# A change to a kernel

A Trainium2 kernel in raw Bass. Each change is traced through the code before it is run; then its result is given, and at the end why.

## The inputs

The reference program's inputs, by name, type and shape:

~~~text
x: float32 [32, 32, 256]
itok_B_1_198: int32 [32]
itok_Bx257_0_4111: int32 [32, 257]
itok_B_37_3939: int32 [32]
L0_cond_weights: float32 [200, 32, 32]
L1_cond_Wq: float32 [256, 256]
L1_cond_Wk: float32 [128, 256]
L1_cond_Wv: float32 [128, 256]
L1_cond_Wo: float32 [256, 256]
L1_cond_q_norm_scale: float32 [32]
L1_cond_k_norm_scale: float32 [32]
L1_cond_k_blocks: float32 [4112, 4, 16, 32]
L1_cond_v_blocks: float32 [4112, 4, 16, 32]
~~~

## The kernel

This version passes the check below. Parts that the changes do not touch are left out, as marked.

~~~python
from contextlib import ExitStack
import numpy as np
import concourse.bass as bass
from concourse import mybir
P = 128
B, C, T = 32, 32, 256
S = 200
H, G, HD = 8, 4, 32
H2 = H // G
BLOCK, WINDOW, NBLK = 16, 128, 257
NPHYS = 16 * NBLK
THETA, EPS = 10000.0, 1e-06
SCALE = 256.0 ** -0.5
QB = P // C
NQ = B // QB
ROWS = B * C
QUAD = 32
MS = WINDOW // BLOCK
EN = 3
PART = 4
NE = EN * B
# ... lines 22 to 28 stand in the diff
BROW = BLOCK * KV
BIG = 8192.0
NOWHERE = 65536.0
# ... lines 32 to 42 left out
def two_pi_parts():
    parts, rest = [], 2 * np.pi
    for _ in range(2):
        scale = 2.0 ** (11 - np.floor(np.log2(rest)))
# ... lines 47 to 87 left out
def constants():
    where, width = const_slices()
    c = np.zeros((P, width), np.float32)
    p = np.arange(P)
# ... lines 92 to 97 stand in the diff
    c[:B, where["pick_j"]] = (np.arange(B)[:, None] // QB == np.arange(NQ)[None, :])
    c[:B, where["pick_b"]] = np.eye(B)
    holds = p % QB == 0
# ... lines 101 to 107 left out
    half = HD // 2
    c[:, where["inv_freq"]] = np.float32(1) / np.float32(THETA) ** (np.arange(half, dtype=np.float32) / half)
    c[:, where["quarter"]] = 0.25
# ... lines 111 to 117 stand in the diff
    c[:, where["unit_t"]] = p[:, None] % C
    c[:, where["ident"]] = np.eye(P)
# ... lines 120 to 135 stand in the diff
            return ctx.enter_context(nc.sbuf_tensor(name, shape, dt))
        def sem(name):
            return ctx.enter_context(nc.semaphore(name))
        cst = sb("cst", [P, width - SPREAD_COLS])
        at_cst = {name: slice(w.start - SPREAD_COLS, w.stop - SPREAD_COLS) for name, w in where.items()}
        def const(name, rows=slice(0, P)):
            return cst[rows, at_cst[name]]
# ... lines 143 to 150 left out
        x_sb = sb("x_sb", [P, NQ, T])
        wqkv_sb = sb("wqkv_sb", [P, 2, 512])
        wo_sb = sb("wo_sb", [P, 2, T])
        nscale = sb("nscale", [P, 2, HD])
        wcd = sb("wcd", [P, NQ, C])
# ... lines 156 to 160 left out
        blk_i = sb("blk_i", [P, 3], I32)
        blk_f = sb("blk_f", [P, 3])
        KVm = sb("KVm", [P, 2, BROW])
        KVt = sb("KVt", [P, BROW])
# ... lines 165 to 172 left out
        kvr_f = sb("kvr_f", [P, 2, B])
        follows = sb("follows", [P, NE])
        reach_of = sb("reach_of", [P, 2, B, EN])
        entry_diag = sb("entry_diag", [P, NE])
# ... lines 177 to 180 left out
        idx_rep = sb("idx_rep", [P, 3], I32)
# ... lines 182 to 190 left out
        lo = sb("lo", [P, UNITS])
        hi = sb("hi", [P, UNITS])
        first_key = sb("first_key", [P, UNITS])
        middle = sb("middle", [P, UNITS])
        reach = sb("reach", [P, UNITS])
        mask = sb("mask", [P, UNITS, KEYS], BF16)
        away = mask[:, :, :].bitcast(F16)
        posf = sb("posf", [P, NQ])
        ang = sb("ang", [P, 2, NQ, HD // 2])
# ... lines 200 to 205 left out
        x1 = sb("x1", [P, NQ, T])
        xT = sb("xT", [P, NQ, 2, P])
# ... lines 208 to 211 left out
        warm = sb("warm", [P, 1])
        newkv = sb("newkv", [P, NQ, KV])
        q_cos = xT[:, :, :, :].rearrange("p j f r -> p j (f r)")
        q_sin = sb("q_sin", [P, NQ, H * HD])
# ... lines 216 to 221 stand in the diff
        nmax = sb("nmax", [P, UNITS, G])
        esum = sb("esum", [P, UNITS, G])
        rsum = sb("rsum", [P, UNITS, G])
        Pm = sb("Pm", [P, 3, G, KEYS])
        Pt = sb("Pt", [P, 2, G, 2, 64])
        PT2 = sb("PT2", [P, 2, G, P])
        def reused(t, at, shape):
            flat = t.rearrange("p b h t -> p (b h t)") if len(t.shape) == 4 else t
            n = int(np.prod(shape))
            names = "abc"[:len(shape)]
            return flat[:, at:at + n].rearrange(f"p ({' '.join(names)}) -> p {' '.join(names)}",
                                                **dict(zip(names, shape)))
        PT1 = reused(newkv[:, :, :].rearrange("p j n -> p (j n)"), 0, (2, G, P))
        oT = reused(newkv[:, :, :].rearrange("p j n -> p (j n)"), 2 * G * P, (2, H2, P))
        spread = KT[0:B, 6:10, :].rearrange("p b k -> p (b k)")[:, 0:SPREAD_COLS]
        spread_kv, spread_j, pick_kv = spread[:, 0:3 * P], spread[:, 3 * P:4 * P], spread[:, 4 * P:4 * P + NQ + B]
# ... lines 238 to 245 stand in the diff
        def two_tiles(i):
            return bank[i][:, :].rearrange("p (j n) -> p j n", j=2)
        ps_slots = (bank[4][:, 0:1], bank[5][:, 0:2])
# ... lines 249 to 254 left out
        ps_PT1, ps_PT2 = bank[4], bank[5]
        ps_oT = bank[6][:, 0:2 * P]
        ps_y = bank[7][:, 0:T]
# ... lines 258 to 264 stand in the diff
        slots_done = sem("slots_done")
        slots_ps = sem("slots_ps")
        pos_ps = sem("pos_ps")
# ... lines 268 to 270 left out
        blk_tail_here = sem("blk_tail_here")
        blk_main_here = sem("blk_main_here")
        tails_here = sem("tails_here")
        mains_here = [sem(f"mains_here{h}") for h in range(2)]
        tails_stored = sem("tails_stored")
        new_stored = sem("new_stored")
        tails_again = sem("tails_again")
        mains_again = [sem(f"mains_again{h}") for h in range(2)]
# ... lines 279 to 284 left out
        pos_done = sem("pos_done")
        turns_done = sem("turns_done")
        trig_arg = sem("trig_arg")
        trig_done = sem("trig_done")
# ... lines 289 to 294 stand in the diff
        rows_ps = sem("rows_ps")
        rows_taken = sem("rows_taken")
        idx_rep_done = sem("idx_rep_done")
        idx_dest_done = sem("idx_dest_done")
        xT_ps = sem("xT_ps")
# ... lines 300 to 307 stand in the diff
        tails_zero = sem("tails_zero")
        lengths_taken = sem("lengths_taken")
        kv_ps = sem("kv_ps")
# ... lines 311 to 313 left out
        newk_done = sem("newk_done")
        newv_done = sem("newv_done")
        qp_ps = sem("qp_ps")
# ... lines 317 to 320 left out
        qrow_done = sem("qrow_done")
        x1_ps = sem("x1_ps")
        x1_done = sem("x1_done")
# ... lines 324 to 346 left out
        def half(g):
            return slice(HALF * g, HALF * (g + 1))
        wqkv_rows = w_qkv.rearrange("(k p) n -> p k n", p=P)
# ... lines 350 to 356 stand in the diff
                                                                     SECOND_CONSTS))
        KT_ORDER = (0, 1, 2, 3, 8, 9, 10, 11, 4, 5, 6, 7)
        KT_ACT = KT_ORDER[0::2]
        def key_bank(n):
            return bank[n % 4 + (4 if n >= 8 else 0)]
        def copy_keys(copy, n):
            o = BLOCK // 4 * (n % 4)
            if 4 <= n < 8:
                return copy(KT[:, :, WINDOW:].rearrange("p b (e o) -> p b e o", o=BLOCK)[:, :, :, o:o + 4],
                            key_bank(n)[:, :].rearrange("p (o b e) -> p b e o", o=4, e=PART)[:, :, 0:EN, :])
# ... lines 367 to 372 stand in the diff
            x_rows = x.rearrange("(j p) f -> p j f", p=P)
            sp.dma_start(kv_col[:, :], kv_len.rearrange("(b a) -> b a", a=1)).then_inc(l_kvcol, 16)
# ... lines 375 to 389 stand in the diff
                    sp.wait_ge(mains_again[q // (NQ // 2)], 16)
                for b in range(QB * q, QB * (q + 1)):
                    at = MS * (b % BH)
# ... lines 393 to 412 stand in the diff
                sp.wait_ge(y_done, q + 1)
                sp.dma_start(out_rows[:, q, :], x1[:, q, :]).then_inc(y_stored, 16)
            sp.wait_ge(y_stored, 16 * NQ)
        @block.gpsimd
        def _(pool):
            def pick(i):
                return bass.IndirectOffsetOnAxis(ap=i, axis=0)
            nc.gpsimd.memset(wsel, 0.0).then_inc(wsel_zero, 1)
            nc.gpsimd.memset(blk_i[:, 2:3], int(BIG)).then_inc(tails_zero, 1)
            nc.gpsimd.memset(ones[:, :], 1.0).then_inc(ones_done, 1)
            nc.gpsimd.memset(KVt[:, :].rearrange("p (o f) -> p o f", f=KV)[:, :, 0:G * HD], 0.0).then_inc(tails_zero, 1)
            nc.gpsimd.memset(reach_of[:, 0, :, 0:2], float(BLOCK)).then_inc(ones_done, 1)
            nc.gpsimd.memset(reach_of[:, 0, :, 2], 0.0).then_inc(ones_done, 1)
            nc.gpsimd.memset(reach_of[:, 1, :, :], 0.0).then_inc(ones_done, 1)
            pool.wait_ge(tails_zero, 2)
            pool.wait_ge(idx_table_done, 1)
            pool.indirect_dma_start(blk_i[:, 2:3], None, table_cells, pick(idx_table[:, 2:3]),
                                    bounds_check=B * (NBLK + 1) - 1, oob_is_err=False).then_inc(blk_tail_here, 16)
            pool.wait_ge(wsel_zero, 1)
            pool.wait_ge(cond_done, 1)
            pool.indirect_dma_start(wsel, None, cond_w, pick(cond_at[:, 0:1]),
                                    bounds_check=S - 1, oob_is_err=False).then_inc(wsel_here, 16)
            def main_cells(h):
                pool.indirect_dma_start(blk_i[:, h:h + 1], None, table_cells, pick(idx_table[:, h:h + 1]),
                                        bounds_check=B * (NBLK + 1) - 1, oob_is_err=False).then_inc(blk_main_here, 16)
            def mains(h):
                pool.indirect_dma_start(KVm[:, h, :], None, cache_blocks, pick(blk_i[:, h:h + 1]),
                                        bounds_check=NPHYS - 1, oob_is_err=False).then_inc(mains_here[h], 16)
            pool.wait_ge(blk_tail_here, 16)
            pool.indirect_dma_start(KVt[:, :], None, cache_blocks, pick(blk_i[:, 2:3]),
                                    bounds_check=NPHYS - 1, oob_is_err=False).then_inc(tails_here, 16)
# ... lines 444 to 484 stand in the diff
                                        inverse.to_broadcast([P, G, TAIL]), ALU.mult).then_inc(tail_norm_done, 1)
        @block.scalar
        def _(act):
            act.dma_start(cond_col[:, :], cond.rearrange("(b a) -> b a", a=1)).then_inc(l_condcol, 16)
            act.dma_start(cst[:, 0:first - lead], consts[:, lead:first]).then_inc(l_cst1, 16)
            act.dma_start(cst[:, first - lead:after_ident - lead], consts[:, first:after_ident]).then_inc(l_ident, 16)
            act.dma_start(cst[:, after_ident - lead:second - lead], consts[:, after_ident:second]).then_inc(l_cst2, 16)
            act_steps = [0]
            def act_step(ins):
                act_steps[0] += 1
# ... lines 495 to 518 stand in the diff
            nc.scalar.activation(turns[:, :, :, :], turns[:, :, :, :], ACT.Identity, bias=minus
# ... lines 520 to 529 stand in the diff
                                     two_tiles(k)[:, :, 0:G * HD].rearrange("p j (h d) -> p j h d", d=HD),
                                     ACT.Square).then_inc(k_sq_done, 1)
                nc.scalar.copy(newkv[:, 2 * k:2 * k + 2, G * HD:], two_tiles(k)[:, :, G * HD:]
                               ).then_inc(newv_done, 1)
            def key_norms(k):
# ... lines 535 to 588 stand in the diff
                    src = slice(QUAD * i, QUAD * (i + 1))
# ... lines 590 to 595 stand in the diff
            for n in KT_ACT:
                place_keys(n)
            def exps(u):
# ... lines 599 to 606 left out
            def copy_pt2(q):
# ... lines 608 to 610 left out
                nc.scalar.copy(PT2[:, q % 2, :, :].rearrange("p g m -> p (g m)"), ps_PT2[:, :]).then_inc(pt2_done, 1)
            def copy_ot(q):
# ... lines 613 to 615 left out
                nc.scalar.copy(oT[:, q % 2, :, :].rearrange("p h (i t) -> p i h t", i=QB),
                               ps_oT.rearrange("p (i h t) -> p i h t", i=QB, h=H2)).then_inc(ot_done, 1)
# ... lines 618 to 625 left out
        def _(dve):
            steps = [0]
            def step(ins):
                steps[0] += 1
                ins.then_inc(dve_own, 1)
            def sync():
                dve.wait_ge(dve_own, steps[0])
            def link(ins):
                step(ins)
                sync()
# ... lines 636 to 640 left out
            nc.vector.tensor_scalar(kv_picked[:, :], pick_kv, kv_f[:, 0:1], None, ALU.mult).then_inc(slots_done, 1)
# ... lines 642 to 644 left out
            for n, of in enumerate((slice(2, 3), slice(0, 2))):
# ... lines 646 to 650 left out
                if n == 1:
                    nc.vector.tensor_tensor(cond_at[:, :], ps_cond, const("cond_base"), ALU.add).then_inc(cond_done, 1)
            dve.wait_ge(pos_ps, 1)
            nc.vector.tensor_scalar(posf[:, :], ps_pos, const("row_t"), None, ALU.add).then_inc(pos_done, 1)
            step(nc.vector.tensor_copy(kvj_i[:, :], ps_pos))
# ... lines 656 to 661 stand in the diff
            step(nc.vector.tensor_scalar(blk_no[:, 0, :], pos_i[:, :], 4, None, ALU.arith_shift_right))
            link(nc.vector.tensor_scalar(blk_no[:, 1, :], kvj_i[:, :], 4, None, ALU.arith_shift_right))
            link(nc.vector.tensor_scalar(kvr_i[:, 1, :], kvr_i[:, 1, :], 4, None, ALU.arith_shift_right))
# ... lines 665 to 669 left out
            step(nc.vector.tensor_scalar(follows[:, :], const("entry_no"), const("entry"), None, ALU.is_gt))
            step(nc.vector.tensor_scalar(reach_of[:, 0, :, 0], kvr_f[:, 0, :], -1.0, float(BLOCK), ALU.mult, ALU.add))
            step(nc.vector.tensor_copy(reach_of[:, 1, :, 2], kvr_f[:, 0, :]))
            step(nc.vector.tensor_tensor(
# ... lines 674 to 700 stand in the diff
            nc.vector.tensor_tensor(
                wcd[:, :, :], turned[:, 0:C:QB, :],
# ... lines 703 to 708 stand in the diff
            link(nc.vector.tensor_scalar(ang[:, 1, :, :], ang[:, 1, :, :], PI / 2, None, ALU.add))
            nc.vector.tensor_scalar(ang[:, :, :, :], ang[:, :, :, :], PI, -PI, ALU.min, ALU.max).then_inc(trig_arg, 1)
            dve.wait_ge(entry_ps, 1)
# ... lines 712 to 742 left out
            def rotate_keys(k):
                dve.wait_ge(newv_done, k + 1)
                src = two_tiles(k)[:, :, 0:G * HD].rearrange("p j (h d) -> p j h d", d=HD)
                tile, tiles, at = 2 * k, slice(2 * k, 2 * k + 2), k % 2
# ... lines 747 to 751 left out
                nc.vector.tensor_reduce(ssk[:, tiles, :], sqk[:, tiles, :, :], X, ALU.add).then_inc(k_ss_done, 1)
# ... lines 753 to 755 left out
                link(nc.vector.reciprocal(ssk[:, tiles, :], ssk[:, tiles, :]))
                nc.vector.tensor_tensor(
                    newkv[:, tiles, 0:G * HD].rearrange("p j (h d) -> p j h d", d=HD), rk1[:, at, :, :, :],
# ... lines 759 to 764 stand in the diff
                e_hot[:, :, :].rearrange("p (a j) e -> p a j e", a=1).to_broadcast([P, 3, NQ, EN]), ALU.mult
            ).then_inc(rows_taken, 1)
            dve.wait_ge(rows_taken, 1)
# ... lines 768 to 775 left out
            nc.vector.scalar_tensor_tensor(idx_dest[:, :], lost[:, 0, :], -float(BLOCK), dest_f[:, :],
                                           ALU.add, ALU.add).then_inc(idx_dest_done, 1)
# ... lines 778 to 788 left out
            nc.vector.scalar_tensor_tensor(idx_rep[:, 0:2], rep_of[:, :], -1.0, no_rep[:, :],
                                           ALU.add, ALU.add).then_inc(idx_rep_done, 1)
# ... lines 791 to 793 left out
            for k in range(NQ // 2):
                dve.wait_ge(q_sq_done, k + 1)
                src = two_tiles(4 + k).rearrange("p j (h d) -> p j h d", d=HD)
                nc.vector.tensor_tensor(heads(q_cos, k), src, table(cosw, 0, 2 * k, 0, HD, H), ALU.mult
                                        ).then_inc(qrow_done, 1)
                nc.vector.tensor_tensor(heads(q_sin, k)[:, :, :, 0:nh], src[:, :, :, nh:],
                                        table(sinw, 0, 2 * k, 0, nh, H), ALU.mult).then_inc(qrow_done, 1)
                nc.vector.tensor_tensor(heads(q_sin, k)[:, :, :, nh:], src[:, :, :, 0:nh],
                                        table(sinw, 0, 2 * k, nh, nh, H), ALU.mult).then_inc(qrow_done, 1)
            for g in range(2):
                nc.vector.tensor_reduce(ssq[:, half(g), :], sqq[:, half(g), :, :], X, ALU.add).then_inc(q_ss_done, 1)
            for u in range(UNITS):
                dve.wait_ge(away_done, u + 1)
                nc.vector.tensor_scalar(mask[:, u, :], away[:, u, :], reach[:, u:u + 1], MASKED,
                                        ALU.is_gt, ALU.mult).then_inc(mask_done, 1)
            dve.wait_ge(q_rms_done, 2 * QB)
# ... lines 810 to 814 left out
            def masked(u):
                if u == 0:
                    dve.wait_ge(mask_done, UNITS)
# ... lines 818 to 834 left out
            def finish_y(q):
                dve.wait_ge(y_ps, q + 1)
                if q == 0:
                    dve.wait_ge(x1_done, NQ // 2)
                nc.vector.tensor_tensor(x1[:, q, :], ps_y, x1[:, q, :], ALU.add).then_inc(y_done, 1)
# ... lines 840 to 849 left out
        def _(pe):
            def x_columns(k):
                for j in range(2):
                    for f in range(2):
# ... lines 854 to 881 stand in the diff
                last = nc.tensor.matmul(ps_slots[0][:, :] if k == 2 else ps_slots[1][:, k:k + 1],
                                        spread_kv[:, P * k:P * (k + 1)], slot_f[:, :],
                                        start=(k != 1), stop=(k == 2), skip_group_check=True)
                if k == 2:
                    last.then_inc(slots_ps, 1)
# ... lines 887 to 895 left out
            pe.wait_ge(l_x[0], 16)
            x_columns(0)
            x_columns(1)
# ... lines 899 to 944 stand in the diff
                            last = nc.tensor.matmul(bank[4 + k][:, 256 * h + P * j:256 * h + P * (j + 1)],
# ... lines 946 to 958 stand in the diff
                    keys = slice((o + k) * KV, (o + k) * KV + G * HD)
                    if 4 <= n < 8:
                        last = nc.tensor.transpose(key_bank(n)[:, P * k:P * (k + 1)], KVt[:, keys], ident)
                    else:
                        last = nc.tensor.transpose(key_bank(n)[:, P * k:P * (k + 1)], KVm[:, n // 8, keys], ident)
                last.then_inc(kt_ps, 1)
            for n in KT_ORDER:
                if n in (0, 8):
                    pe.wait_ge(mains_here[n // 8], 16)
                    pe.wait_ge(mains_again[n // 8], 16)
                if n < 4:
                    pe.wait_ge(x1_done, n + 1)
                if n >= 8:
                    pe.wait_ge(qt_done, n - 7)
                if n == 4:
                    pe.wait_ge(tails_again, 16)
# ... lines 975 to 979 left out
            def scores(u):
# ... lines 981 to 983 left out
                for par in range(2):
                    b = 2 * u + par
                    for g in range(G):
                        if u >= 1 and par == 0:
                            pe.wait_ge(masked_done, G * (u - 1) + g + 1)
                        rows = slice(QUAD * g, QUAD * (g + 1))
                        last = nc.tensor.matmul(ps_S[g][64 * par:64 * (par + 1), 0:KEYS],
                                                QT[rows, b, :, :].rearrange("p h t -> p (h t)"), KT[rows, b, :],
                                                start=True, stop=True, skip_group_check=True)
                        if par == 1:
                            last.then_inc(s_ps[g], 1)
            def p_columns(u):
# ... lines 996 to 998 left out
                for g in range(G):
                    last = nc.tensor.transpose(ps_PT1[:, P * g:P * (g + 1)], Pm[:, u % 3, g, 0:WINDOW], ident)
                last.then_inc(pt1_ps, 1)
            def p_tail_columns(q):
# ... lines 1003 to 1005 left out
                for g in range(G):
                    last = nc.tensor.transpose(ps_PT2[:, P * g:P * (g + 1)], Pt[:, q % 2, g, :, :].rearrange("p u k -> p (u k)"), ident)
                last.then_inc(pt2_ps, 1)
            def values(u):
                if u % 2 == 0:
                    pe.wait_ge(values_here[u // 2], 16 * QB)
# ... lines 1012 to 1021 left out
                last.then_inc(ot_ps, 1)
            def tail_part(q):
# ... lines 1024 to 1034 left out
                last.then_inc(quad_ps, 1)
# ... lines 1036 to 1066 left out
    mask_left, mask_band = mask_constants()
# ... lines 1068 to 1088 left out
    new_rows = nc.dram_tensor("new_rows", (ROWS, 2 * G * HD), F32, kind="Internal").ap()
# ... lines 1090 to 1093 left out
~~~

## The check

Each version is built for the chip and then run in the instruction-level simulator with its race detector on. The run must end, and the outputs must be finite and agree with the reference within bounds. A version can fail by a data race, a semaphore race, a deadlock, NaN or inf, wrong values, a read of memory that it has not written, or a refusal by the build. The simulator fills memory that was never written with NaN and refuses most reads of bytes that still belong to an earlier tile.

## Change 1, to the kernel above

~~~diff
--- before.py
+++ after.py
@@ -22,7 +22,6 @@
 KEYS = (MS + EN) * BLOCK
 TAIL = EN * BLOCK
 BH = P // MS
-Q_SUMS = 2
 UNITS = B // 2
 HALF = 4
 KV = 2 * G * HD
@@ -92,6 +91,7 @@
     tail_batch, tail_at = p // PART, p % PART
     real = tail_at < EN
     entry = EN * tail_batch + np.minimum(tail_at, EN - 1)
+    place = PART * tail_batch + np.minimum(tail_at, EN - 1)
     batch_at = np.stack([p // MS, BH + p // MS, tail_batch])
     c[:B, where["spread_kv"]] = (np.arange(B)[:, None, None] == batch_at[None]).reshape(B, -1)
     c[:B, where["spread_j"]] = (np.arange(B)[:, None] % QB == p[None, :] // QUAD)
@@ -111,7 +111,7 @@
     c[:, where["magic"]] = (MAGIC, -MAGIC)
     c[:, where["eps"]] = EPS
     c[:, where["eye32"]] = (p[:, None] % C == np.arange(C)[None, :])
-    c[:, where["entry"]] = entry[:, None] + 1
+    c[:, where["entry"]] = place[:, None] + 1
     c[:, where["rep_base"]] = np.where(real, -1.0, BIG)[:, None]
     c[:, where["entry_pick"]] = (entry[:, None] == np.arange(NE)[None, :]) & real[:, None]
     c[:, where["three"]] = np.arange(EN)
@@ -120,16 +120,16 @@
     c[:, where["same_i"]] = (tail_batch[:, None] % QB == p[None, :] // QUAD)
     je = np.arange(NQ * EN)
     c[:, where["pick_je"]] = (tail_batch[:, None] // QB == je[None, :] // EN) & (tail_at[:, None] == je[None, :] % EN)
-    c[:, where["entry_no"]] = np.arange(NE) + 1
+    c[:, where["entry_no"]] = PART * (np.arange(NE) // EN) + np.arange(NE) % EN + 1
     c[:, where["keys"]] = np.arange(KEYS)
     return c
 def mask_constants():
-    return np.zeros((1, 1), np.float32), np.zeros((1, 1), np.float32)
+    return np.zeros((BLOCK, 2 * B * G * HD), np.float32), np.zeros((1, 1), np.float32)
 def build(nc, x, cond, kv_len, tables_len, cond_w, w_qkv, w_o, q_scale, k_scale, kv_rows,
-          consts, mask_left, mask_band, out, new_rows, dyn_mask_dram):
+          consts, zero_rows, mask_band, out, new_rows, dyn_mask_dram):
     where, width = const_slices()
     C1, C2, C3 = two_pi_parts()
-    tail_image = nc.dram_tensor("tail_image", (NE, BROW), F32, kind="Internal").ap()
+    tail_image = nc.dram_tensor("tail_image", (P, BROW), F32, kind="Internal").ap()
     tail_values = nc.dram_tensor("tail_values", (B, TAIL, G * HD), F32, kind="Internal").ap()
     with ExitStack() as ctx:
         def sb(name, shape, dt=F32):
@@ -216,6 +216,7 @@
         q_scale_rows = sb("q_scale_rows", [P, UNITS, G])
         V1 = sb("V1", [P, B, G * HD])
         V2 = sb("V2", [P, B, G * HD])
+        bd = V1[:, B - NQ:, :]
         KT = sb("KT", [P, B, KEYS])
         QT = sb("QT", [P, B, H2, C])
         Sm = sb("Sm", [P, 2, G, KEYS])
@@ -238,8 +239,8 @@
         spread_cond = spread[:, 4 * P + NQ + B:]
         wsel = KT[:, 0:6, :].rearrange("p b k -> p (b k)")[:, 0:C * C]
         turned = KT[:, 10:16, :].rearrange("p b k -> p (b k)")[:, 0:C * C].rearrange("c (r d) -> c r d", r=C)
-        kv_plain = KT[:, 16:28, :].rearrange("p b k -> p (b k)")[:, 0:NQ * KV].rearrange("p (j n) -> p j n", j=NQ)
-        q_plain = QT[:, :, :, :].rearrange("p b h t -> p (b h t)").rearrange("p (j n) -> p j n", j=NQ)
+        kv_plain = KT[:, 16:28, :].rearrange("p b k -> p (b k)")[:, 0:QB * KV].rearrange("p (j n) -> p j n", j=QB)
+        x1T = reused(QT[:, :, :, :], 0, (NQ, 2, P))
         sqk = reused(Sm[:, :, :, :], 0, (NQ, G, HD))
         sqq = reused(Pm[:, :, :, :], 0, (NQ, H, HD))
         bank = [ctx.enter_context(nc.psum_tensor(f"bank{i}", [P, 512], F32)) for i in range(8)]
@@ -258,7 +259,6 @@
         l_kvcol, l_spread, l_condcol, l_cst1, l_ident, l_cst2, l_cst3, l_wq, l_wkv, l_wo, l_scale = (
             sem(n) for n in ("l_kvcol", "l_spread", "l_condcol", "l_cst1", "l_ident", "l_cst2", "l_cst3", "l_wq", "l_wkv",
                              "l_wo", "l_scale"))
-        q_sum_done = sem("q_sum_done")
         l_x = [sem(f"l_x{g}") for g in range(2)]
         wsel_here = sem("wsel_here")
         wcd_done = sem("wcd_done")
@@ -289,6 +289,7 @@
         limits_done = sem("limits_done")
         mask_done = sem("mask_done")
         pad_zero = sem("pad_zero")
+        pad_stored = sem("pad_stored")
         diag_done = sem("diag_done")
         entry_ps = sem("entry_ps")
         rows_pick_done = sem("rows_pick_done")
@@ -300,8 +301,10 @@
         xT_done = sem("xT_done")
         kv_plain_ps = sem("kv_plain_ps")
         kv_plain_done = sem("kv_plain_done")
-        q_plain_ps = sem("q_plain_ps")
-        q_plain_done = sem("q_plain_done")
+        x1T_ps = sem("x1T_ps")
+        x1T_done = sem("x1T_done")
+        bd_done = sem("bd_done")
+        ang_done = sem("ang_done")
         wsel_zero = sem("wsel_zero")
         cond_ready = sem("cond_ready")
         cond_done = sem("cond_done")
@@ -350,7 +353,6 @@
         table_cells = tables_len.rearrange("b (n a) -> (b n) a", a=1)
         cache_blocks = kv_rows.rearrange("(n o) f -> n (o f)", o=BLOCK)
         image_rows = tail_image.rearrange("n (o f) -> (n o) f", f=KV)
-        image_entries = tail_image.rearrange("(b e) f -> e b f", e=EN)
         value_entries = tail_values.rearrange("b (e o) d -> e b o d", o=BLOCK)
         sizes = list(CONST_COLS.values())
         lead, first, after_ident, second = (sum(sizes[:n]) for n in (LEAD_CONSTS, FIRST_CONSTS, IDENT_CONSTS,
@@ -367,6 +369,8 @@
             batches = slice(BH * (n // 8), BH * (n // 8 + 1))
             return copy(KT[:, batches, 0:WINDOW].rearrange("p b (s o) -> p b s o", o=BLOCK)[:, :, :, o:o + 4],
                         key_bank(n)[:, :].rearrange("p (o b s) -> p b s o", o=4, s=MS))
+        X1T_ORDER = (2, 3, 0, 1)
+        X1T_BANK = (6, 4, 5, 6)
         block = ctx.enter_context(nc.Block())
         @block.sync
         def _(sp):
@@ -375,15 +379,18 @@
             sp.dma_start(spread, consts[0:B, 0:SPREAD_COLS]).then_inc(l_spread, 16)
             sp.dma_start(x_sb[:, half(0), :], x_rows[:, half(0), :]).then_inc(l_x[0], 16)
             sp.dma_start(wqkv_sb[:, :, H * HD:], wqkv_rows[:, :, H * HD:]).then_inc(l_wkv, 16)
+            sp.dma_start(x_sb[:, half(1), :], x_rows[:, half(1), :]).then_inc(l_x[1], 16)
+            sp.wait_ge(blk_tail_here, 16)
             sp.dma_start(nscale[:, 1, :], every_partition(k_scale, HD)).then_inc(l_scale, 16)
             sp.dma_start(nscale[:, 0, :], every_partition(q_scale, HD)).then_inc(l_scale, 16)
-            sp.dma_start(x_sb[:, half(1), :], x_rows[:, half(1), :]).then_inc(l_x[1], 16)
             sp.dma_start(wqkv_sb[:, :, 0:H * HD], wqkv_rows[:, :, 0:H * HD]).then_inc(l_wq, 16)
             sp.dma_start(cst[:, second - lead:], consts[:, second:]).then_inc(l_cst3, 16)
             sp.wait_ge(tails_here, 16)
-            for e in range(EN):
-                sp.dma_start(image_entries[e], KVt[e::PART, :]).then_inc(tails_stored, 16)
+            sp.dma_start(tail_image[:, :], KVt[:, :]).then_inc(tails_stored, 16)
             sp.dma_start(wo_sb[:, :, :], w_o.rearrange("(k p) n -> p k n", p=P)).then_inc(l_wo, 16)
+            pad = zero_rows.bitcast(F32).rearrange("k (b d) -> k b d", b=B)
+            for odd in range(2):
+                sp.dma_start(V2[64 * odd + TAIL:64 * (odd + 1), :, :], pad).then_inc(pad_stored, 16)
             def place_values(q):
                 if q % (NQ // 2) == 0:
                     sp.wait_ge(mains_here[q // (NQ // 2)], 16)
@@ -393,20 +400,20 @@
                     sp.dma_start(V1[:, b, :],
                                  KVm[at:at + MS, b // BH, :].rearrange("s (o f) -> s o f", f=KV)[:, :, G * HD:]
                                  ).then_inc(values_here[q], 16)
-            place_values(0)
-            place_values(1)
             sp.wait_ge(tails_again, 16)
             for e in range(EN):
                 sp.dma_start(value_entries[e], KVt[e::PART, :].rearrange("p (o f) -> p o f", f=KV)[:, :, G * HD:]
                              ).then_inc(tail_values_stored, 16)
+            place_values(0)
             sp.wait_ge(tail_values_stored, 16 * EN)
-            sp.wait_ge(pad_zero, 2)
             for odd in range(2):
                 for par in range(2):
                     sp.dma_start(V2[64 * odd:64 * odd + TAIL, 2 * odd + par::QB, :],
                                  tail_values[2 * odd + par::QB].rearrange("q k d -> k q d")
                                  ).then_inc(tail_values_here, 16)
-            for q in range(2, NQ):
+            for q in range(1, NQ):
+                if q == 3 * NQ // 4:
+                    sp.wait_ge(x1_ps, NQ // 2)
                 place_values(q)
             out_rows = out.rearrange("(j p) f -> p j f", p=P)
             for q in range(NQ):
@@ -444,41 +451,34 @@
             pool.wait_ge(idx_table_done, 2)
             main_cells(0)
             main_cells(1)
-            nc.gpsimd.memset(Pt[:, :, :, :, :].rearrange("p s g u k -> p (s g u k)"), 0.0).then_inc(pad_zero, 1)
             pool.wait_ge(blk_main_here, 32)
             pool.wait_ge(tails_here, 16)
             for h in range(2):
                 mains(h)
-            pool.wait_ge(tails_stored, 16 * EN)
+            nc.gpsimd.memset(Pt[:, :, :, :, :].rearrange("p s g u k -> p (s g u k)"), 0.0).then_inc(pad_zero, 1)
+            pool.wait_ge(tails_stored, 16)
             pool.wait_ge(idx_dest_done, 1)
             for j in range(NQ):
                 if j % 2 == 0:
                     pool.wait_ge(newk_done, j // 2 + 1)
                     pool.wait_ge(newv_done, j // 2 + 1)
                 pool.indirect_dma_start(image_rows, pick(idx_dest[:, j:j + 1]), newkv[:, j, :], None,
-                                        bounds_check=NE * BLOCK - 1, oob_is_err=False).then_inc(new_stored, 16)
-            for k in range(Q_SUMS):
-                pool.wait_ge(qrow_done, 3 * (k + 1))
-                tiles = slice(2 * k, 2 * k + 2)
-                nc.gpsimd.tensor_tensor(q_cos[:, tiles, :], q_cos[:, tiles, :], q_sin[:, tiles, :], ALU.add
-                                        ).then_inc(q_sum_done, 1)
+                                        bounds_check=P * BLOCK - 1, oob_is_err=False).then_inc(new_stored, 16)
             pool.wait_ge(new_stored, 16 * NQ)
             pool.wait_ge(idx_rep_done, 1)
-            pool.wait_ge(mains_here[0], 16)
-            pool.indirect_dma_start(KVm[:, 0, :], None, tail_image, pick(idx_rep[:, 0:1]),
-                                    bounds_check=NE - 1, oob_is_err=False).then_inc(mains_again[0], 16)
-            pool.wait_ge(mains_here[1], 16)
-            pool.indirect_dma_start(KVm[:, 1, :], None, tail_image, pick(idx_rep[:, 1:2]),
-                                    bounds_check=NE - 1, oob_is_err=False).then_inc(mains_again[1], 16)
             pool.indirect_dma_start(KVt[:, :], None, tail_image, pick(idx_rep[:, 2:3]),
-                                    bounds_check=NE - 1, oob_is_err=False).then_inc(tails_again, 16)
+                                    bounds_check=P - 1, oob_is_err=False).then_inc(tails_again, 16)
+            for h in range(2):
+                pool.wait_ge(mains_here[h], 16)
+                pool.indirect_dma_start(KVm[:, h, :], None, tail_image, pick(idx_rep[:, h:h + 1]),
+                                        bounds_check=P - 1, oob_is_err=False).then_inc(mains_again[h], 16)
             for u in range(UNITS):
                 pool.wait_ge(rsum_done, u + 1)
                 inverse = rsum[:, u, :].rearrange("p (g a) -> p g a", a=1)
                 nc.gpsimd.tensor_tensor(Pm[:, u % 3, :, 0:WINDOW], Pm[:, u % 3, :, 0:WINDOW],
                                         inverse.to_broadcast([P, G, WINDOW]), ALU.mult).then_inc(norm_done, 1)
                 if u == 0:
-                    pool.wait_ge(pad_zero, 2)
+                    pool.wait_ge(pad_zero, 1)
                 if u >= 4 and u % 2 == 0:
                     pool.wait_ge(pt2_ps, u // 2 - 1)
                 nc.gpsimd.tensor_tensor(Pt[:, u // 2 % 2, :, u % 2, 0:TAIL], Pm[:, u % 3, :, WINDOW:],
@@ -495,24 +495,20 @@
                 ins.then_inc(act_own, 1)
             def act_sync():
                 act.wait_ge(act_own, act_steps[0])
-            nc.scalar.memzero(V2[:, :, :].rearrange("p b d -> p (b d)")).then_inc(pad_zero, 1)
+            act_step(nc.scalar.memzero(bd.rearrange("p j r -> p (j r)")))
             def place_xT(k):
                 act.wait_ge(xT_ps, k + 1)
                 nc.scalar.copy(xT[:, 2 * k:2 * k + 2, :, :].rearrange("p j f r -> p (j f r)"), bank[k][:, :]
                                ).then_inc(xT_done, 1)
             act.wait_ge(l_cst1, 16)
             plus, minus = (const("magic")[:, k:k + 1] for k in range(2))
-            act.wait_ge(pos_done, 1)
-            for j in range(NQ):
-                act_step(nc.scalar.activation(
-                    ang[:, :, j, :],
-                    const("inv_freq").rearrange("p (k f) -> p k f", k=1).to_broadcast([P, 2, HD // 2]),
-                    ACT.Copy, scale=posf[:, j:j + 1]))
+            nc.scalar.activation(warm[:, :], const("quarter"), ACT.Sin)
             place_xT(0)
-            act_sync()
+            act.wait_ge(ang_done, 1)
             act_step(nc.scalar.activation(turns[:, 1, :, :], ang[:, 1, :, :], ACT.Identity, scale=INV_2PI,
                                           bias=const("quarter")))
             act_step(nc.scalar.activation(turns[:, 0, :, :], ang[:, 0, :, :], ACT.Copy, scale=INV_2PI))
+            place_xT(1)
             act_sync()
             act_step(nc.scalar.activation(turns[:, :, :, :], turns[:, :, :, :], ACT.Identity, bias=plus))
             act_sync()
@@ -520,10 +516,17 @@
                                  ).then_inc(turns_done, 1)
             def place_kv(k):
                 act.wait_ge(kv_plain_ps, k + 1)
-                nc.scalar.copy(kv_plain[:, 2 * k:2 * k + 2, :], two_tiles(4 + k % 3)).then_inc(kv_plain_done, 1)
-            def place_q(k):
-                act.wait_ge(q_plain_ps, k + 1)
-                nc.scalar.copy(q_plain[:, 2 * k:2 * k + 2, :], two_tiles(4 + k)).then_inc(q_plain_done, 1)
+                nc.scalar.copy(kv_plain[:, 2 * k:2 * k + 2, :], two_tiles(4 + k)).then_inc(kv_plain_done, 1)
+            def spread_weights():
+                act.wait_ge(wcd_done, 1)
+                for i in range(QB):
+                    rows = slice(QUAD * i, QUAD * (i + 1))
+                    nc.scalar.copy(bd[rows, :, rows], wcd[rows, :, :]).then_inc(bd_done, 1)
+            def place_x1T(n):
+                k = X1T_ORDER[n]
+                act.wait_ge(x1T_ps, n + 1)
+                nc.scalar.copy(x1T[:, 2 * k:2 * k + 2, :, :].rearrange("p j f r -> p (j f r)"), bank[X1T_BANK[n]][:, :]
+                               ).then_inc(x1T_done, 1)
             def split_kv(k):
                 act.wait_ge(kv_ps, k + 1)
                 nc.scalar.activation(sqk[:, 2 * k:2 * k + 2, :, :],
@@ -535,54 +538,52 @@
                 act.wait_ge(k_ss_done, k + 1)
                 nc.scalar.activation(ssk[:, 2 * k:2 * k + 2, :], ssk[:, 2 * k:2 * k + 2, :], ACT.Sqrt,
                                      bias=const("eps"), scale=1.0 / HD).then_inc(k_rms_done, 1)
-            place_xT(1)
             place_kv(0)
+            place_kv(1)
+            spread_weights()
+            split_kv(0)
+            split_kv(1)
             act.wait_ge(trig_arg, 1)
             nc.scalar.activation(trig[:, :, :, :], ang[:, :, :, :], ACT.Sin).then_inc(trig_done, 1)
+            place_x1T(0)
+            place_x1T(1)
             nc.scalar.activation(warm[:, :], const("eps"), ACT.Sqrt)
-            place_kv(1)
-            split_kv(0)
-            place_xT(2)
-            place_xT(3)
-            split_kv(1)
-            act.wait_ge(limits_done, 2)
-            act.wait_ge(l_cst3, 16)
             def distances(units):
                 for u in units:
                     nc.scalar.activation(away[:, u, :], const("keys"), ACT.Abs, bias=middle[:, u:u + 1]
                                          ).then_inc(away_done, 1)
-            place_kv(2)
-            key_norms(0)
-            place_kv(3)
-            split_kv(2)
-            key_norms(1)
-            split_kv(3)
-            distances(range(0, 3))
-            key_norms(2)
-            place_q(0)
-            distances(range(3, 6))
-            key_norms(3)
-            place_q(1)
             def q_squares(k):
                 act.wait_ge(qp_ps, k + 1)
                 nc.scalar.activation(sqq[:, 2 * k:2 * k + 2, :, :],
                                      two_tiles(4 + k).rearrange("p j (h d) -> p j h d", d=HD),
                                      ACT.Square).then_inc(q_sq_done, 1)
+            split_kv(2)
+            act.wait_ge(limits_done, 2)
+            act.wait_ge(l_cst3, 16)
+            distances(range(0, 3))
+            split_kv(3)
+            key_norms(0)
+            place_x1T(2)
+            place_x1T(3)
+            key_norms(1)
+            distances(range(3, 6))
             q_squares(0)
-            place_q(2)
+            key_norms(2)
+            distances(range(6, 8))
             q_squares(1)
-            place_q(3)
+            key_norms(3)
             q_squares(2)
-            distances(range(6, 9))
+            distances(range(8, 12))
             q_squares(3)
-            distances(range(9, UNITS))
+            distances(range(12, UNITS))
+            for k in range(NQ // 2):
+                act.wait_ge(x1_ps, k + 1)
+                nc.scalar.copy(x1[:, 2 * k:2 * k + 2, :].rearrange("p j f -> p (j f)"), bank[k][:, :]
+                               ).then_inc(x1_done, 1)
             for k in range(NQ // 2):
                 act.wait_ge(qt_ps, k + 1)
                 nc.scalar.copy(QT[:, 8 * k:8 * (k + 1), :, :],
                                bank[4 + k][:, :].rearrange("p (h b t) -> p b h t", h=H2, b=8)).then_inc(qt_done, 1)
-                act.wait_ge(x1_ps, k + 1)
-                nc.scalar.copy(x1[:, 2 * k:2 * k + 2, :].rearrange("p j f -> p (j f)"), bank[k][:, :]
-                               ).then_inc(x1_done, 1)
             act.wait_ge(q_ss_done, 2)
             for i in range(QB):
                 for h in range(H2):
@@ -590,6 +591,7 @@
                     to = slice(64 * (i % 2) + QUAD * h, 64 * (i % 2) + QUAD * (h + 1))
                     nc.scalar.activation(q_scale_rows[to, i // 2:UNITS:2, :], ssq[src, :, G * h:G * (h + 1)],
                                          ACT.Sqrt, bias=const("eps", src), scale=1.0 / HD).then_inc(q_rms_done, 1)
+            nc.scalar.activation(warm[:, :], const("eps"), ACT.Exp)
             def place_keys(n):
                 act.wait_ge(kt_ps, KT_ORDER.index(n) + 1)
                 copy_keys(nc.scalar.copy, n).then_inc(kt_act, 1)
@@ -656,6 +658,11 @@
             nc.vector.tensor_copy(kvr_i[:, 1, :], ps_kv).then_inc(lengths_taken, 1)
             dve.wait_ge(lengths_taken, 1)
             dve.wait_ge(pos_done, 1)
+            nc.vector.tensor_tensor(
+                ang[:, :, :, :], const("inv_freq").rearrange("p (k j f) -> p k j f", k=1, j=1).to_broadcast(
+                    [P, 2, NQ, HD // 2]),
+                posf[:, :].rearrange("p (k j f) -> p k j f", k=1, f=1).to_broadcast([P, 2, NQ, HD // 2]), ALU.mult
+            ).then_inc(ang_done, 1)
             link(nc.vector.tensor_copy(pos_i[:, :], posf[:, :]))
             step(nc.vector.tensor_scalar(kvr_i[:, 0, :], kvr_i[:, 1, :], BLOCK - 1, None, ALU.bitwise_and))
             step(nc.vector.tensor_scalar(off_i[:, :], pos_i[:, :], BLOCK - 1, None, ALU.bitwise_and))
@@ -674,27 +681,14 @@
                 e_hot[:, :, :], own_e[:, :].rearrange("p (j a) -> p j a", a=1).to_broadcast([P, NQ, EN]),
                 const("three").rearrange("p (a e) -> p a e", a=1).to_broadcast([P, NQ, EN]), ALU.is_equal))
             sync()
+            dve.wait_ge(blk_tail_here, 16)
+            link(nc.vector.tensor_copy(blk_f[:, 2:3], blk_i[:, 2:3]))
+            nc.vector.tensor_scalar(entry_diag[:, :], const("entry_pick"), blk_f[:, 2:3], None,
+                                    ALU.mult).then_inc(diag_done, 1)
             step(nc.vector.tensor_tensor(
                 reach_of[:, :, :, :].rearrange("p w b e -> p w (b e)"),
                 reach_of[:, :, :, :].rearrange("p w b e -> p w (b e)"),
                 follows[:, :].rearrange("p (a n) -> p a n", a=1).to_broadcast([P, 2, NE]), ALU.mult))
-            for par in range(2):
-                rows = slice(64 * par, 64 * (par + 1))
-                step(nc.vector.tensor_scalar(lo[rows, :], kvr_f[rows, 0, par:B:2], const("unit_t", rows), 1.0,
-                                             ALU.add, ALU.add))
-                step(nc.vector.tensor_scalar(first_key[rows, :], kvr_f[rows, 1, par:B:2], -float(BLOCK),
-                                             float(WINDOW), ALU.mult, ALU.add))
-            sync()
-            step(nc.vector.tensor_scalar(hi[:, :], lo[:, :], float(WINDOW - 1), None, ALU.add))
-            link(nc.vector.tensor_tensor(lo[:, :], lo[:, :], first_key[:, :], ALU.max))
-            step(nc.vector.tensor_tensor(middle[:, :], hi[:, :], lo[:, :], ALU.add))
-            link(nc.vector.tensor_tensor(reach[:, :], hi[:, :], lo[:, :], ALU.subtract))
-            nc.vector.tensor_scalar(middle[:, :], middle[:, :], -0.5, None, ALU.mult).then_inc(limits_done, 1)
-            nc.vector.tensor_scalar(reach[:, :], reach[:, :], 0.5, 0.25, ALU.mult, ALU.add).then_inc(limits_done, 1)
-            dve.wait_ge(blk_tail_here, 16)
-            link(nc.vector.tensor_copy(blk_f[:, 2:3], blk_i[:, 2:3]))
-            nc.vector.tensor_scalar(entry_diag[:, :], const("entry_pick"), blk_f[:, 2:3], None,
-                                    ALU.mult).then_inc(diag_done, 1)
             dve.wait_ge(wsel_here, 16)
             link(nc.vector.transpose(turned.rearrange("c r d -> c d r"),
                                      wsel.rearrange("r (c d) -> r d c", c=C)))
@@ -703,6 +697,7 @@
                 const("eye32").rearrange("p (a d) -> p a d", a=1).to_broadcast([P, NQ, C]), ALU.add
             ).then_inc(wcd_done, 1)
             dve.wait_ge(turns_done, 1)
+            dve.wait_ge(ang_done, 1)
             for part in (C1, C2, C3):
                 link(nc.vector.scalar_tensor_tensor(ang[:, :, :, :], turns[:, :, :, :], -part, ang[:, :, :, :],
                                                     ALU.mult, ALU.add))
@@ -759,6 +754,19 @@
                     ssk[:, tiles, :].rearrange("p j (h a) -> p j h a", a=1).to_broadcast([P, 2, G, HD]), ALU.mult
                 ).then_inc(newk_done, 1)
             rotation_tables(1)
+            for par in range(2):
+                rows = slice(64 * par, 64 * (par + 1))
+                step(nc.vector.tensor_scalar(lo[rows, :], kvr_f[rows, 0, par:B:2], const("unit_t", rows), 1.0,
+                                             ALU.add, ALU.add))
+                step(nc.vector.tensor_scalar(first_key[rows, :], kvr_f[rows, 1, par:B:2], -float(BLOCK),
+                                             float(WINDOW), ALU.mult, ALU.add))
+            sync()
+            step(nc.vector.tensor_scalar(hi[:, :], lo[:, :], float(WINDOW - 1), None, ALU.add))
+            link(nc.vector.tensor_tensor(lo[:, :], lo[:, :], first_key[:, :], ALU.max))
+            step(nc.vector.tensor_tensor(middle[:, :], hi[:, :], lo[:, :], ALU.add))
+            link(nc.vector.tensor_tensor(reach[:, :], hi[:, :], lo[:, :], ALU.subtract))
+            nc.vector.tensor_scalar(middle[:, :], middle[:, :], -0.5, None, ALU.mult).then_inc(limits_done, 1)
+            nc.vector.tensor_scalar(reach[:, :], reach[:, :], 0.5, 0.25, ALU.mult, ALU.add).then_inc(limits_done, 1)
             dve.wait_ge(rows_ps, 1)
             nc.vector.tensor_tensor(
                 own_sel[:, :, :, :], ps_rows.rearrange("p (w j e) -> p w j e", w=3, e=EN),
@@ -854,28 +862,36 @@
                         last = nc.tensor.transpose(two_tiles(k)[:, j, P * f:P * (f + 1)],
                                                    x_sb[:, 2 * k + j, P * f:P * (f + 1)], ident)
                 last.then_inc(xT_ps, 1)
-            def project(k, to, columns, done):
+            def project(k, from_, to, columns, done):
                 for j in range(2):
                     for f in range(2):
-                        last = nc.tensor.matmul(to[:, j, :], xT[:, 2 * k + j, f, :], wqkv_sb[:, f, columns],
+                        last = nc.tensor.matmul(to[:, j, :], from_[:, 2 * k + j, f, :], wqkv_sb[:, f, columns],
                                                 start=(f == 0), stop=(f == 1))
                 last.then_inc(done, 1)
+            def project_plain(k):
+                pe.wait_ge(xT_done, k + 1)
+                project(k, xT, two_tiles(4 + k), slice(H * HD, 512), kv_plain_ps)
+            def mixed_columns(n):
+                k = X1T_ORDER[n]
+                for j in range(2):
+                    for f in range(2):
+                        last = nc.tensor.matmul(two_tiles(X1T_BANK[n])[:, j, P * f:P * (f + 1)],
+                                                x_sb[:, 2 * k + j, P * f:P * (f + 1)], bd[:, 2 * k + j, :],
+                                                start=True, stop=True)
+                last.then_inc(x1T_ps, 1)
             def project_kv(k):
+                pe.wait_ge(x1T_done, X1T_ORDER.index(k) + 1)
+                project(k, x1T, two_tiles(k), slice(H * HD, 512), kv_ps)
+            def mix_kv(k):
+                pe.wait_ge(kv_plain_done, k + 1)
                 pe.wait_ge(xT_done, k + 1)
-                if k == 3:
-                    pe.wait_ge(kv_plain_done, 1)
-                project(k, two_tiles(4 + k % 3), slice(H * HD, 512), kv_plain_ps)
-            def mix(k, to, plain, done):
                 for j in range(2):
                     for i in range(QB):
                         rows = slice(QUAD * i, QUAD * (i + 1))
-                        last = nc.tensor.matmul(to[rows, j, :], wcd[rows, 2 * k + j, :], plain[rows, 2 * k + j, :],
-                                                start=True, stop=True, skip_group_check=True)
-                last.then_inc(done, 1)
-            def mix_kv(k):
-                pe.wait_ge(kv_plain_done, k + 1)
-                pe.wait_ge(xT_done, k + 1)
-                mix(k, two_tiles(k), kv_plain, kv_ps)
+                        last = nc.tensor.matmul(two_tiles(k)[rows, j, :], wcd[rows, 2 * k + j, :],
+                                                kv_plain[rows, 2 * k + j, :], start=True, stop=True,
+                                                skip_group_check=True)
+                last.then_inc(kv_ps, 1)
             pe.wait_ge(l_spread, 16)
             pe.wait_ge(slots_done, 1)
             for n, k in enumerate((2, 0, 1)):
@@ -899,46 +915,48 @@
             pe.wait_ge(l_wkv, 16)
             pe.wait_ge(idx_table_done, 2)
             pe.wait_ge(cond_done, 1)
-            project_kv(0)
+            project_plain(0)
             pe.wait_ge(diag_done, 1)
             nc.tensor.matmul(ps_entry, ones[:, :], entry_diag[:, :], start=True, stop=True).then_inc(entry_ps, 1)
-            project_kv(1)
+            project_plain(1)
             pe.wait_ge(wcd_done, 1)
             mix_kv(0)
+            mix_kv(1)
+            pe.wait_ge(bd_done, QB)
             pe.wait_ge(l_x[1], 16)
-            x_columns(2)
-            x_columns(3)
-            mix_kv(1)
+            pe.wait_ge(lengths_taken, 1)
+            mixed_columns(0)
+            mixed_columns(1)
             pe.wait_ge(rows_pick_done, 1)
             pe.wait_ge(entry_taken, 1)
             nc.tensor.matmul(ps_rows, const("same_i"), row_pick[:, :, :].rearrange("p w n -> p (w n)"),
                              start=True, stop=True, skip_group_check=True).then_inc(rows_ps, 1)
-            pe.wait_ge(lengths_taken, 1)
             project_kv(2)
             project_kv(3)
-            mix_kv(2)
-            mix_kv(3)
+            mixed_columns(2)
+            mixed_columns(3)
             def project_q(k):
-                project(k, two_tiles(4 + k), slice(0, H * HD), q_plain_ps)
-            def mix_q(k):
-                pe.wait_ge(q_plain_done, k + 1)
-                mix(k, two_tiles(4 + k), q_plain, qp_ps)
+                if k < 2:
+                    pe.wait_ge(x1T_done, X1T_ORDER.index(k) + 1)
+                project(k, x1T, two_tiles(4 + k), slice(0, H * HD), qp_ps)
             pe.wait_ge(l_wq, 16)
-            pe.wait_ge(kv_plain_done, 4)
             project_q(0)
             project_q(1)
-            mix_q(0)
             project_q(2)
-            mix_q(1)
             pe.wait_ge(rows_taken, 1)
             project_q(3)
-            mix_q(2)
-            mix_q(3)
+            def x1_rows(k):
+                pe.wait_ge(newv_done, k + 1)
+                pe.wait_ge(newk_done, k + 1)
+                for j in range(2):
+                    last = nc.tensor.matmul(two_tiles(k)[:, j, :], bd[:, 2 * k + j, :], x_sb[:, 2 * k + j, :],
+                                            start=True, stop=True, skip_group_check=True)
+                last.then_inc(x1_ps, 1)
+            for k in range(NQ // 2):
+                x1_rows(k)
             def q_columns(k):
                 pe.wait_ge(qrow_done, 3 * (k + 1))
-                if k < Q_SUMS:
-                    pe.wait_ge(q_sum_done, k + 1)
-                parts = (q_cos,) if k < Q_SUMS else (q_cos, q_sin)
+                parts = (q_cos, q_sin)
                 for h in range(H2):
                     for j in range(2):
                         for part in parts:
@@ -946,13 +964,8 @@
                                                     part[:, 2 * k + j, P * h:P * (h + 1)], ident,
                                                     start=(part is q_cos), stop=(part is parts[-1]))
                 last.then_inc(qt_ps, 1)
-            def x1_rows(k):
-                pe.wait_ge(newv_done, k + 1)
-                pe.wait_ge(newk_done, k + 1)
-                mix(k, two_tiles(k), x_sb, x1_ps)
             for k in range(NQ // 2):
                 q_columns(k)
-                x1_rows(k)
             def k_columns(n):
                 o = 4 * (n % 4)
                 for k in range(4):
~~~

### Trace

1. The hunks in order.
 - `Q_SUMS` goes. `place` is added; the `entry` and `entry_no` constants move to a stride of 4.
 - `mask_constants` now returns (16, 8192) zeros, taken by `build` as `zero_rows`. `tail_image` grows to P rows.
 - `bd` becomes an alias of V1 batches 24..31. `kv_plain` shrinks to 4 tiles in KT, and `x1T` replaces `q_plain` in QT.
 - Semaphores: `q_sum_done` and `q_plain_*` leave; `pad_stored`, `x1T_*`, `bd_done` and `ang_done` come.
 - SP: loads are reordered, one store fills `tail_image`, two pad DMAs write V2, `sp.wait_ge(pad_zero, 2)` goes, and `place_values` gains a wait on `x1_ps`.
 - Pool: the Pt memset moves, the sums go, the bounds become P, and the tail gather goes first.
 - ACT: memzero of V2 becomes memzero of `bd`; `spread_weights` and `place_x1T` are added.
 - DVE: `ang` is computed here, and the limits move later.
 - PE: `mixed_columns`, a direct `project_kv` and `project_q`, and a full-width `x1_rows`.

2. Constants. With PART = 4 and EN = 3, partitions 0, 1, 2, 3 get places 0, 1, 2, 2; partition 127 gets 126. `entry_no` is 4*(n//3) + n%3 + 1, so n = 0, 3, 95 give 1, 5, 127. Both sides of `follows` use the same increasing map, so the comparison is preserved. `entry_pick` still uses `entry`. Row 4b+e of `tail_image` is KVt partition 4b+e, which fits the whole-tile store.

3. Is every row of `tail_image` written before the gathers? `tail_image[:, :], KVt[:, :]` covers 128 rows and raises `tails_stored` to 16; Pool waits for 16. The scatter then updates rows below P*BLOCK, and `new_stored` at 128 precedes the gathers. This closes.

4. `bd`: who writes it before PE reads? ACT's memzero is an `act_step`. The first `act_sync()`, after `place_xT(1)`, covers it, well before `spread_weights`. That function waits `wcd_done`, then copies 4 diagonal blocks: i = 0 writes rows 0:32, i = 3 rows 96:128, each with +1 on `bd_done`. PE waits `bd_done` >= QB = 4. At the other end, values for batches 24..31 belong to q = 6 and 7. At q = 6, `sp.wait_ge(x1_ps, NQ // 2)` waits for all four `x1_rows`, the last readers of `bd`. This closes too.

5. Banks under the new PE order. `project_plain(0)` and `(1)` use banks 4 and 5; `mix_kv` waits `kv_plain_done` 1, then 2, so both are drained. `mixed_columns(0)` (k = 2) takes bank 6 and `(1)` (k = 3) bank 4. `project_kv(3)` waits `x1T_done` >= 2, so banks 6 and 4 are drained before `mixed_columns(2)` on bank 5 and `(3)` on bank 6. `project_q(0)` waits `x1T_done` >= 3 and writes bank 4; q(1) waits 4 and writes bank 5; q(2) writes bank 6, already drained. q(3) on bank 7 follows `rows_taken`. No conflict appears in the printed lines.

6. Could ACT and PE block each other? ACT runs `place_kv(0)`, `place_kv(1)`, then `spread_weights`, then `split_kv(0)`; PE runs `mix_kv(0)` and `mix_kv(1)` before waiting for `bd_done`. `place_x1T(0)` comes after `trig_arg`, whose printed inputs, `turns_done` and `ang_done`, come earlier. `limits_done` now follows `rotation_tables(1)`, and ACT waits for it after `split_kv(2)`, whose input needs `x1T_done` = 1 and, ahead of it on PE, `rows_pick_done` and `entry_taken`. No cycle is visible; the order of some DVE calls is left out.

7. Aliases. `x1T` needs 8*2*128 = 2048 floats, the size of QT. `copy` into QT waits `qt_ps`, raised after all `project_q` on PE, and the Trainium skill's TensorE page says matmuls complete in program order. `kv_plain` uses 1024 of the 2112 floats in KT batches 16..27. Fine.

8. V2 padding. Formerly ACT's memzero covered all of V2, `.then_inc(pad_zero, 1)`, and SP held `sp.wait_ge(pad_zero, 2)` ahead of the tail-value DMAs. So any reader waiting for `tail_values_here` also followed the zeroing. Now `sp.dma_start(V2[64 * odd + TAIL:64 * (odd + 1), :, :], pad).then_inc(pad_stored, 16)` writes rows 48:64 and 112:128. The shape is right: 8192 columns, if 2-byte, read as F32 give 4096 = 32*128.

9. Who waits for `pad_stored`? The diff has its declaration and two increments, ending at 32. No wait on it is added anywhere; since the name is new, an unchanged left-out line cannot hold one. `pool.wait_ge(pad_zero, 1)` counts only the Pt memset.

10. Does another edge order the pad writes? SP issues them before the tail-value DMAs on its queue, and PE can follow `tail_values_here`. The Trainium skill's DMA page says completion is not FIFO per issuing engine and that the same queue does not order two DMAs. The pad DMA spans 16 partitions and the later ones 48, so they are separate transfers. No wait on `pad_stored` itself comes before PE's tail matmuls.

11. Are the pad rows read? Pt holds 64 columns per unit, 48 real and 16 zeroed, transposed whole into PT2; `tail_part` itself is left out. The earlier zeroing of V2 and these pad writes only make sense if the contraction spans the pad rows. Rows 0:48 of batches 2 and 3 mod 4 are also no longer written, which matters only if that unseen matmul takes 128 rows.

12. Ranking: the unwaited pad DMA against PE's V2 read comes first, as a likely data race. An unwritten-row read depends on unseen lines and ranks second. Remaining doubt: a detector that orders DMAs of one queue would let it through. Forecast: a data race on V2.

Verdict before the run: it fails with a data race (chance of passing: 24 in 100).

### Result

The version produced NaN or inf.

~~~text
NonfiniteError: KVt has 65536 nan elements, 12.5%
~~~

## Trying a fix

The message counts 65536 NaN elements in `KVt`, 12.5% of its 128 * 4096. Pool's memset zeroes only columns `0:G * HD` of each 256-wide row, the keys. The value half holds 16 * 128 = 2048 elements per partition, so 65536 is 32 partitions: most likely those with `tail_at` = 3, whose `blk_i` entry stays `BIG`, so the bounded gather skips them. The old stores read `KVt[e::PART, :]` for e = 0, 1, 2 and missed them; `sp.dma_start(tail_image[:, :], KVt[:, :])` reads them. Step 3 checked only the image's writing. A repair can initialise the value half before the gather; widening the memset keeps the single store. The removed zeroing wait on V2 has no direct successor: `pad_stored` is never awaited, so SP should wait for 32.

~~~diff
--- before.py
+++ after.py
@@ -407,4 +407,5 @@
             place_values(0)
             sp.wait_ge(tail_values_stored, 16 * EN)
+            sp.wait_ge(pad_stored, 32)
             for odd in range(2):
                 for par in range(2):
@@ -428,5 +429,5 @@
             nc.gpsimd.memset(blk_i[:, 2:3], int(BIG)).then_inc(tails_zero, 1)
             nc.gpsimd.memset(ones[:, :], 1.0).then_inc(ones_done, 1)
-            nc.gpsimd.memset(KVt[:, :].rearrange("p (o f) -> p o f", f=KV)[:, :, 0:G * HD], 0.0).then_inc(tails_zero, 1)
+            nc.gpsimd.memset(KVt[:, :], 0.0).then_inc(tails_zero, 1)
             nc.gpsimd.memset(reach_of[:, 0, :, 0:2], float(BLOCK)).then_inc(ones_done, 1)
             nc.gpsimd.memset(reach_of[:, 0, :, 2], 0.0).then_inc(ones_done, 1)
~~~

The full memset still brings `tails_zero` to 2, which Pool awaits before the gather, so all of `KVt` is defined when stored. Two pad DMAs give `pad_stored` exactly 32, and neither depends on a later SP step, so the wait cannot deadlock; a reader of V2 that awaits `tail_values_here` then follows the padding too. The main risk is another fault hidden behind the early NaN, in left-out index arithmetic or bank use. Chance of passing: 77 in 100.

The patched version read memory that it had not written, or went out of bounds.

~~~text
RuntimeError: Attempt to read data for sbuf tensor V2 (id: 79) accessed memory that's partially uninitialized
~~~

### A second try, on top of the first

The run stopped at another error: the `KVt` NaN is gone, and a fault that it hid, raised as a doubt in step 11, now shows. The message names a read of V2 that covers unwritten bytes. The pad DMAs write rows 48:64 and 112:128 of all 32 batches. The tail-value DMAs write rows 0:48 only for batches 0 and 1 mod 4, and rows 64:112 only for batches 2 and 3. The opposite 48 rows of every batch lost their zeros when the change dropped the memzero of V2. `tail_part` is left out; likely it contracts all 128 partitions, so those rows must be zero, not merely initialised. Eight DMAs of the 16-row `pad` cover V2 and keep the zeroing off ACT. They must land before the values overwrite them, so SP's wait becomes 128.

~~~diff
--- before.py
+++ after.py
@@ -390,6 +390,6 @@
             sp.dma_start(wo_sb[:, :, :], w_o.rearrange("(k p) n -> p k n", p=P)).then_inc(l_wo, 16)
             pad = zero_rows.bitcast(F32).rearrange("k (b d) -> k b d", b=B)
-            for odd in range(2):
-                sp.dma_start(V2[64 * odd + TAIL:64 * (odd + 1), :, :], pad).then_inc(pad_stored, 16)
+            for at in range(0, P, BLOCK):
+                sp.dma_start(V2[at:at + BLOCK, :, :], pad).then_inc(pad_stored, 16)
             def place_values(q):
                 if q % (NQ // 2) == 0:
@@ -407,5 +407,5 @@
             place_values(0)
             sp.wait_ge(tail_values_stored, 16 * EN)
-            sp.wait_ge(pad_stored, 32)
+            sp.wait_ge(pad_stored, 16 * (P // BLOCK))
             for odd in range(2):
                 for par in range(2):
~~~

Eight disjoint blocks of 16 rows zero all of V2, and 8 * 16 = 128 is the full count of `pad_stored`. SP issues the tail-value DMAs only after it, so no zero can overwrite a value, and a reader waiting for `tail_values_here` follows both. The wait depends only on DMAs issued earlier, so it cannot deadlock. What remains is a later fault in lines not shown, such as a bank or alias race. Chance of passing: 82 in 100.

The patched version passed the check.

The run confirms the two patches together; no run tested the `pad_stored` wait alone, and the patched version was not run on a chip. The last patch cures the unwritten read. That `tail_part` takes 128 rows is a guess at left-out lines, which the second message supports. It gives up the narrow padding: eight DMAs replace two. The first patch already made the tail-value DMAs wait for the padding; now that the rows overlap, the values need that order.

## Why change 1 failed

The rule that decides the first case comes from the check: unwritten memory is NaN, and a whole-tile DMA reads every byte of its source. Before the change the stride `e::PART` over `range(EN)` kept the fourth partitions out of every printed store. By the printed lines a chip would likely suffer nothing there: stale bytes would reach rows 4b+3 of `tail_image`, which `place` never names, and the values taken later are again `KVt[e::PART]`.

The second fault is also a read of bytes that nothing had written, but its bytes matter. ACT's memzero of all of V2, with SP's wait on `pad_zero`, had protected it. If `tail_part` contracts all 128 partitions, the other unit's half of PT2 holds real probabilities, so the matching V2 rows have to be zero. A chip would then likely add stale bytes times those weights to the output. Not run on a chip.

The trace in hindsight. Step 3 asked whether every row of `tail_image` was written and closed on "covers 128 rows". It checked the destination and assumed the source, KVt, was fully written. Step 2 had met the same thing, noting that partitions 2 and 3 share place 2 and that the image "fits the whole-tile store", without asking what partition 3 holds. The printed memset, limited to `0:G * HD`, beside the removed `KVt[e::PART, :]` store, would have shown it.

Step 11 named half of the rows of V2 that lost their zeros, rows 0:48 of batches 2 and 3 mod 4, and missed rows 64:112 of batches 0 and 1 mod 4. The second run bore its doubt out; step 12 ranked an unwritten-row read second because it depends on unseen lines. It ranked the race of steps 8 to 11 first without checking which event comes earlier: the `tail_image` store is issued before the pad DMAs. No run shows that race; the first patch already carried a wait. The patched version waits for all 128 counts before the tail-value DMAs.

To carry over. When several strided transfers are merged into one whole-tile transfer, or a whole-tile zeroing is narrowed to a few rows, check that every byte still read was written, and with the value that its reader needs: a stride, a memset or a bounded gather may leave part of the tile untouched.
